# A change to a kernel

A Trainium2 kernel in raw Bass. Each change is traced through the code before it is run; then its result is given, and at the end why.

## The kernel

This version passes the check below. Parts that the changes do not touch are left out, as marked.

~~~python
import concourse.bass as bass
from concourse import mybir
from contextlib import ExitStack
def gnn_stack_kernel(
    nc, x, src, dst, edge_attr, W0, root, gamma, beta, W_l, W_r, att, bias1,
    gW0, gb0, gW1, gb1, gW2, gb2, W3, b3, out,
):
    fp32 = mybir.dt.float32
    bf16 = mybir.dt.bfloat16
    i32 = mybir.dt.int32
    ALU = mybir.AluOpType
    ACT = mybir.ActivationFunctionType
    AX = mybir.AxisListType.X
    P = 128
    N, F = x.shape
    E = src.shape[0]
    D = edge_attr.shape[1]
    KS = W0.shape[0]
    T = (N + P - 1) // P
    TF = N // P
    NR = N - TF * P
    J = 4
    S = 8
    SD = 4
    GE = J * P
    NG = -(-E // (GE * S)) * S
    IT = NG // S
    NB = -(-NG * J // P)
    CH = NB * P
# ... lines 30 to 35 left out
    BIG = 1.0e30
# ... lines 37 to 41 left out
    dst_rows = nc.dram_tensor("dst_rows", (CH * P,), fp32).ap()
    bounds_dram = nc.dram_tensor("bounds_dram", (NB * P // J * 2,), i32).ap()
    ctx = ExitStack()
    with ctx:
        def sb(name, shape, dt=fp32):
            return ctx.enter_context(nc.sbuf_tensor(name, shape, dt))
        def pb(name, cols):
            return ctx.enter_context(nc.psum_tensor(name, [P, cols], fp32))
        def sem(name):
            return ctx.enter_context(nc.semaphore(name))
        X = sb("X", [P, T * F])
        H = sb("H", [P, T * F])
        A = sb("A", [P, T * F])
        R = sb("R", [P, T * F])
        Q = sb("Q", [P, T * 3 * F], bf16)
        Xv, Hv, Av, Rv = (a[:, :].rearrange("p (t f) -> p t f", f=F) for a in (X, H, A, R))
        Qv = Q[:, :].rearrange("p (t s f) -> p t s f", s=3, f=F)
        srci = sb("srci", [P, CH], i32)
        dstf = sb("dstf", [P, CH])
        idx_ring = sb("idx_ring", [P, S * J], i32)
        gath = sb("gath", [P, S * J * P])
        bounds = sb("bounds", [1, NB * P // J * 2], i32)
        gath_spline = gath[:, :].rearrange("p (s j c) -> p s j c", s=S, j=J)[:, :, :, 0:F]
        gath_gat = gath[:, :].rearrange("p (s j c) -> p s j c", s=S, j=J)
        gath_sum = gath[:, :].bitcast(bf16).rearrange("p (s j c) -> p s j c", s=S, j=J)[:, :, :, 0:3 * F]
        ident = sb("ident", [P, P])
        ones = sb("ones", [P, P])
        iota_row = sb("iota_row", [P, P])
        tile_base = sb("tile_base", [P, T])
        node_no = sb("node_no", [P, T])
# ... lines 72 to 74 left out
        w_spline = sb("w_spline", [P, KS // 2 * F])
# ... lines 76 to 82 left out
        att_mat = sb("att_mat", [P, P])
        stage = sb("stage", [P, TG * P])
        hT = sb("hT", [P, TG * P])
        cnt = sb("cnt", [P, T])
        rdeg = sb("rdeg", [P, T])
        dinv = sb("dinv", [P, T])
        mx = sb("mx", [P, T])
        den = sb("den", [P, T])
# ... lines 91 to 97 stand in the diff
        raw_dst = A[:, 0:NB * P].bitcast(i32).rearrange("p (b e) -> p b e", b=NB)
        raw_src = A[:, NB * P:2 * NB * P].bitcast(i32).rearrange("p (b e) -> p b e", b=NB)
        rawf_dst = A[:, 2 * NB * P:3 * NB * P].rearrange("p (b e) -> p b e", b=NB)
        raw_att = R[:, 0:NB * P * D].rearrange("p (b e) -> p b e", b=NB)
# ... lines 102 to 123 stand in the diff
        raw_clear = sem("raw_clear")
        pool_const = sem("pool_const")
        pool_step = sem("pool_step")
        rows_float = sem("rows_float")
        rows_stored = sem("rows_stored")
# ... lines 129 to 132 left out
        bounds_loaded = sem("bounds_loaded")
        link_sem = sem("link_sem")
        node_act = sem("node_act")
        node_vec = sem("node_vec")
        layer_in = sem("layer_in")
# ... lines 138 to 145 stand in the diff
        bn_sum = sem("bn_sum")
        table_rows = sem("table_rows")
        table_ready = sem("table_ready")
        staged = sem("staged")
        prod_t = sem("prod_t")
# ... lines 151 to 154 left out
        idx_ready = [sem(f"idx_ready{s}") for s in range(S)]
        gathered = [sem(f"gathered{s}") for s in range(S)]
        slot_free = [sem(f"slot_free{s}") for s in range(S)]
        bc_ready = [sem(f"bc_ready{s}") for s in range(SD)]
        bc_free = [sem(f"bc_free{s}") for s in range(SD)]
# ... lines 160 to 181 stand in the diff
        block = ctx.enter_context(nc.Block())
        SPLINE, GAT, GCN, SAGE = 0, 1, 2, 5
        G_ROOT, G_GAT, G_GCN, G_SAGE = 0, NT, 2 * NT, 5 * NT
        def vec(k, cols=F):
            return vecs[:, k * F:k * F + cols]
        def over_tiles(ap):
            return ap.unsqueeze(1).to_broadcast([P, T, F])
        def over_features(ap):
            return ap.unsqueeze(2).to_broadcast([P, T, F])
        def wait_apart(eng, register, semaphore, target):
            eng.reg_mov(register, target)
            eng.wait_ge(loaded_edges, 16 * 9)
            eng.wait_ge(semaphore, register)
        def group_bounds(eng, i, regs):
            eng.load(regs, bounds[0:1, bass.ds(i * 2 * S, 2 * S)])
        def tiles(eng, regs, s):
# ... lines 198 to 203 stand in the diff
            for raw, lst in ((raw_dst, dst), (raw_src, src)):
                full = EB * P * P
                sp.dma_start(raw[:, 0:EB, :], lst[0:full].rearrange("(b r e) -> r b e", b=EB, r=P)).then_inc(loaded_edges, 16)
                sp.dma_start(raw[0:ER, EB, :], lst[full:full + ER * P].rearrange("(r e) -> r e", e=P)).then_inc(loaded_edges, 16)
                sp.dma_start(raw[ER:ER + 1, EB, 0:EL], lst[full + ER * P:E].rearrange("(r e) -> r e", r=1)).then_inc(loaded_edges, 16)
            ea = edge_attr.rearrange("e d -> (e d)")
            full = EB * P * P * D
            sp.dma_start(raw_att[:, 0:EB, :], ea[0:full].rearrange("(b r e) -> r b e", b=EB, r=P)).then_inc(loaded_edges, 16)
            sp.dma_start(raw_att[0:ER, EB, :], ea[full:full + ER * P * D].rearrange("(r e) -> r e", r=ER)).then_inc(loaded_edges, 16)
            sp.dma_start(raw_att[ER:ER + 1, EB, 0:EL * D], ea[full + ER * P * D:E * D].rearrange("(r e) -> r e", r=1)).then_inc(loaded_edges, 16)
            sp.dma_start(Xv[:, 0:TF, :], x[0:TF * P, :].rearrange("(t p) f -> p t f", p=P)).then_inc(loaded_nodes, 16)
            sp.dma_start(Xv[0:NR, TF, :], x[TF * P:N, :]).then_inc(loaded_nodes, 16)
            sp.wait_ge(rows_float, 1)
            sp.dma_start(dst_rows.rearrange("(b r e) -> r b e", b=NB, r=P), rawf_dst).then_inc(rows_stored, 16)
            sp.wait_ge(bounds_ready, 1)
# ... lines 219 to 228 stand in the diff
                            sp.wait_ge(bc_free[s % SD], i * (S // SD) + (s // SD + 1))
                            row = dst_rows[bass.ds(i * (S * GE) + s * GE, GE)]
                            sp.dma_start(dst_bc[:, s % SD, :],
# ... lines 232 to 253 stand in the diff
            sp.wait_ge(stored, 32)
        @block.gpsimd
        def _(pool):
            nc.gpsimd.memset(ident[:, :], 0.0).then_inc(pool_step, 1)
            nc.gpsimd.memset(ones[:, :], 1.0).then_inc(pool_step, 1)
            nc.gpsimd.iota(iota_row[:, :], [[1, P]], base=0, channel_multiplier=0,
                           allow_small_or_imprecise_dtypes=True).then_inc(pool_step, 1)
            nc.gpsimd.iota(tile_base[:, :], [[P, T]], base=0, channel_multiplier=0,
                           allow_small_or_imprecise_dtypes=True).then_inc(pool_step, 1)
            nc.gpsimd.iota(node_no[:, :], [[P, T]], base=0, channel_multiplier=1,
                           allow_small_or_imprecise_dtypes=True).then_inc(pool_step, 1)
            pool.wait_ge(pool_step, 5)
            nc.gpsimd.affine_select(out=ident[:, :], in_=ident[:, :], compare_op=ALU.not_equal, fill=1.0,
                                    base=0, pattern=[[-1, P]], channel_multiplier=1).then_inc(pool_const, 1)
            pool_count = pool.alloc_register("pool_count")
            def edge_pass(table, dest, done, tables_stored):
                wait_apart(pool, pool_count, table_ready, tables_stored)
                with pool.Fori(0, IT) as i:
                    for s in range(S):
                        wait_apart(pool, pool_count, idx_ready[s], (i + done + 1) * 16)
                        for j in range(J):
                            nc.gpsimd.indirect_dma_start(
                                out=dest[:, s, j, :], out_offset=None, in_=table,
                                in_offset=bass.IndirectOffsetOnAxis(ap=idx_ring[:, s * J + j:s * J + j + 1], axis=0),
                            ).then_inc(gathered[s], 16)
# ... lines 279 to 284 left out
        def _(act):
# ... lines 286 to 307 left out
            def stage_tiles(parts, first):
                K = sum(p.shape[2] for p in parts)
                to = stage[:, 0:TG * K].rearrange("p (t k) -> p t k", k=K)
                with act.Fori(0, NT) as i:
                    act.wait_ge(prod_t, i + (first + 1))
                    at = 0
                    for part in parts:
                        k = part.shape[2]
                        nc.scalar.activation(to[:, :, at:at + k], part[:, bass.ds(i * TG, TG), :], ACT.Copy).then_inc(staged, 1)
                        at += k
            regs = [act.alloc_register(f"act_bound{k}") for k in range(2 * S)]
            visit = act.alloc_register("act_visit")
# ... lines 320 to 332 stand in the diff
            node_step(bn[:, 3 * F:4 * F], bn[:, 3 * F:4 * F], ACT.Sqrt)
            node_step(H[:, :], H[:, :], ACT.Exp)
            layernorm_steps()
# ... lines 336 to 355 stand in the diff
                stage_tiles([Hv], layer * NT + G_GCN)
                act.wait_ge(split_ask, layer * 2 + 1)
                nc.scalar.activation(Qv[:, :, 0, :], Rv, ACT.Copy).then_inc(split_done, 1)
                act.wait_ge(split_ask, layer * 2 + 2)
                nc.scalar.activation(Qv[:, :, 1, :], Hv, ACT.Copy).then_inc(split_done, 1)
            layernorm_steps()
            node_step(Hv, Qv[:, :, 0, :], ACT.Copy)
            node_step(Rv, Qv[:, :, 1, :], ACT.Copy)
            act.wait_ge(layer_in, 6)
            stage_tiles([Av, Hv], G_SAGE)
        @block.tensor
        def _(pe):
# ... lines 368 to 372 left out
            for n, (rows, k) in enumerate(jobs):
                if n >= 2:
                    pe.wait_ge(set_e, n - 1)
                nc.tensor.transpose(psA[:, (n % 2) * 512:(n % 2) * 512 + P], rows, ident[:, :]).then_inc(set_t, 1)
            nc.tensor.transpose(psB[0:NB, 0:P], cmm[:, 0:NB], ident[:, :]).then_inc(set_t, 1)
            nc.tensor.transpose(psB[0:NB, 512:512 + P], cmm[:, NB:2 * NB], ident[:, :]).then_inc(set_t, 1)
            pe.wait_ge(loaded_params, 16 * 18)
            nc.tensor.transpose(psC[:, 0:F], w3_raw[:, :], ident[0:F, 0:F]).then_inc(set_t, 1)
            pe_count = pe.alloc_register("pe_count")
            def product(K, w, NW, first, parts=1, staged_before=None):
                with pe.Fori(0, NT) as i:
                    wait_apart(pe, pe_count, staged, i * parts + (staged_before + parts))
                    for k in range(TG):
                        ins = nc.tensor.transpose(psA[0:K, k * P:(k + 1) * P], stage[:, k * K:(k + 1) * K], ident[:, :])
                    ins.then_inc(prod_t, 1)
                    pe.wait_ge(prod_te, i + (first + 1))
                    for k in range(TG):
                        ins = nc.tensor.matmul(psB[:, k * NW:(k + 1) * NW], hT[0:K, k * P:(k + 1) * P], w, start=True, stop=True)
                    ins.then_inc(prod_m, 1)
            regs = [pe.alloc_register(f"pe_bound{k}") for k in range(2 * S)]
# ... lines 393 to 446 stand in the diff
                    group_bounds(pe, i, regs)
                    for s in range(S):
                        pe.wait_ge(gathered[s], (i + done + 1) * (16 * J))
                        with tiles(pe, regs, s):
                            pe.reg_add(visit, visit, 1)
                            pe.wait_ge(oh16_ready, visit)
                            for j in range(J):
                                for part in range(3):
                                    ins = nc.tensor.matmul(psD[:, 0:F], oh16v[:, j, :], gath_sum[:, s, j, part * F:(part + 1) * F],
                                                           start=(j == 0 and part == 0), stop=(j == J - 1 and part == 2))
                            ins.then_inc(sum16_ready, 1)
            with pe.Fori(0, 3) as layer:
                wait_apart(pe, pe_count, w_ready, layer + 1)
                with pe.Fori(0, NT) as i:
                    wait_apart(pe, pe_count, staged, layer * NT + i + (2 * NT + 1))
                    for k in range(TG):
                        ins = nc.tensor.transpose(psA[0:F, k * P:(k + 1) * P], stage[:, k * F:(k + 1) * F], ident[:, :])
                    ins.then_inc(prod_t, 1)
                    pe.wait_ge(prod_te, layer * NT + i + (G_GCN + 1))
                    for k in range(TG):
                        ins = nc.tensor.matmul(psB[:, k * F:(k + 1) * F], hT[0:F, k * P:(k + 1) * P], w_cur[:, :], start=True, stop=True)
                    ins.then_inc(prod_m, 1)
# ... lines 469 to 472 left out
        def _(dve):
            chain = [0]
            def link(ins):
                chain[0] += 1
                ins.then_inc(link_sem, 1)
                dve.wait_ge(link_sem, chain[0])
# ... lines 479 to 483 left out
            dve.wait_ge(loaded_edges, 16 * 9)
# ... lines 485 to 490 left out
            for n in range((2 + D) * NB):
# ... lines 492 to 495 left out
                if n < NB:
                    V.tensor_copy(dstf[:, at], ps).then_inc(set_e, 1)
# ... lines 498 to 503 left out
            link(V.tensor_scalar(hat[:, :, :, 0], hat[:, :, :, 1], -1.0, 1.0, ALU.mult, ALU.add))
# ... lines 505 to 507 left out
            V.tensor_reduce(bf[:, :, 0], psB[0:NB, 0:P].rearrange("b (g j) -> b g j", j=J), AX, ALU.min)
            link(V.tensor_reduce(bf[:, :, 1], psB[0:NB, 512:512 + P].rearrange("b (g j) -> b g j", j=J), AX, ALU.max))
            link(V.tensor_scalar(bf[:, :, 0], bf[:, :, 0], float(T * P - 1), None, ALU.min))
            link(V.tensor_tensor(bf[:, :, 1], bf[:, :, 1], bf[:, :, 0], ALU.max))
            link(V.tensor_copy(bnd_i[:, :], bnd_f[:, :]))
            link(V.tensor_scalar(bnd_i[:, :], bnd_i[:, :], 7, None, ALU.arith_shift_right))
# ... lines 514 to 519 stand in the diff
            link(V.memset(cnt[:, :], 0.0))
            for semaphore in slot_free + bc_free + [prod_t]:
                V.engine_nop().then_inc(semaphore, 1)
            asked = [0]
            def ask_act(ins):
                asked[0] += 1
                ins.then_inc(node_vec, 1)
                dve.wait_ge(node_act, asked[0])
            def layernorm_relu():
                link(V.tensor_reduce(s1[:, :], Xv, AX, ALU.add))
                link(V.tensor_scalar(s1[:, :], s1[:, :], 1.0 / F, None, ALU.mult))
                ask_act(V.tensor_tensor(Rv, Xv, over_features(s1[:, :]), ALU.subtract))
                link(V.tensor_reduce(s2[:, :], Hv, AX, ALU.add))
                ask_act(V.tensor_scalar(s2[:, :], s2[:, :], 1.0 / F, EPS, ALU.mult, ALU.add))
                link(V.reciprocal(s2[:, :], s2[:, :]))
                return V.scalar_tensor_tensor(Hv, Rv, 0.0, over_features(s2[:, :]), ALU.max, ALU.mult)
            regs = [dve.alloc_register(f"dve_bound{k}") for k in range(2 * S)]
            visit = dve.alloc_register("dve_visit")
            dve.reg_mov(visit, 0)
            def free_slot(s):
                V.engine_nop().then_inc(slot_free[s], 1)
            dve.wait_ge(loaded_nodes, 32)
            layernorm_relu().then_inc(table_rows, 1)
# ... lines 543 to 548 stand in the diff
                    col = i * (S * J) + s * J
                    h3 = hat[:, bass.ds(col, J), :, :]
                    V.tensor_tensor(hat2, h3[:, :, 1, :].unsqueeze(3).to_broadcast([P, J, 2, 2]),
                                    h3[:, :, 0, :].unsqueeze(2).to_broadcast([P, J, 2, 2]), ALU.mult).then_inc(hat2_ready, 1)
                    dve.wait_ge(hat2_ready, i * S + (s + 1))
                    V.tensor_tensor(hat8, h3[:, :, 2, :].unsqueeze(3).to_broadcast([P, J, 2, 4]),
                                    hat2.rearrange("p j a b -> p j (a b)").unsqueeze(2).to_broadcast([P, J, 2, 4]),
# ... lines 556 to 574 stand in the diff
                    V.tensor_copy(hT[0:K, :], psA[0:K, 0:TG * P]).then_inc(prod_te, 1)
                    dve.wait_ge(prod_m, i + first + 1)
                    evac(i)
            link(V.engine_nop())
            link(V.tensor_scalar(s1[:, :], cnt[:, :], 1.0, None, ALU.max))
            V.reciprocal(rdeg[:, :], s1[:, :])
            ask_act(V.tensor_scalar(s2[:, :], cnt[:, :], 1.0, None, ALU.add))
            V.reciprocal(dinv[:, :], s2[:, :])
            link(V.engine_nop())
            link(V.tensor_tensor(Av, Av, over_features(rdeg[:, :]), ALU.mult))
            def root_out(i):
                at = Av[:, bass.ds(i * TG, TG), :]
                V.tensor_tensor(at, at, psB[:, 0:TG * F].rearrange("p (t f) -> p t f", f=F), ALU.add)
            product_steps(G_ROOT, F, root_out)
            link(V.engine_nop())
            V.tensor_reduce(bn[:, 0:F], Av.rearrange("p t f -> p f t"), AX, ALU.add).then_inc(bn_ask, 1)
# ... lines 591 to 595 left out
            V.tensor_reduce(bn[:, F:2 * F], Hv.rearrange("p t f -> p f t"), AX, ALU.add).then_inc(bn_ask, 1)
# ... lines 597 to 604 left out
            link(V.scalar_tensor_tensor(A[:, :], A[:, :], 0.0, H[:, :], ALU.max, ALU.add))
            link(V.scalar_tensor_tensor(X[:, :], A[:, :], -1.0, X[:, :], ALU.add, ALU.add))
            layernorm_relu().then_inc(layer_in, 1)
            def gat_out(i):
                ps = psB[:, 0:TG * 2 * F].rearrange("p (t a f) -> p t a f", a=2, f=F)
                V.tensor_copy(Av[:, bass.ds(i * TG, TG), :], ps[:, :, 0, :])
                V.tensor_copy(Rv[:, bass.ds(i * TG, TG), :], ps[:, :, 1, :])
            product_steps(G_GAT, F, gat_out)
            V.engine_nop().then_inc(table_rows, 1)
            link(V.engine_nop())
            link(V.tensor_tensor(H[:, :], A[:, :], R[:, :], ALU.add))
            link(V.scalar_tensor_tensor(H[:, :], H[:, :], SLOPE, H[:, :], ALU.mult, ALU.max))
            link(V.tensor_tensor(Hv, Hv, over_tiles(vec(ATT)), ALU.mult))
# ... lines 618 to 651 stand in the diff
            link(V.tensor_tensor(X[:, :], X[:, :], A[:, :], ALU.add))
            link(V.tensor_tensor(Xv, Xv, over_tiles(vec(B1)), ALU.add))
            layernorm_relu().then_inc(layer_in, 1)
            dve.reg_mov(visit, 0)
            def sum_pass():
                with dve.Fori(0, IT) as i:
                    group_bounds(dve, i, regs)
                    for s in range(S):
                        col = i * (S * J) + s * J
                        with tiles(dve, regs, s) as t:
                            dve.reg_add(visit, visit, 1)
                            V.scalar_tensor_tensor(oh16v, iota_row[:, :].unsqueeze(1).to_broadcast([P, J, P]),
                                                   tile_base[:, bass.ds(t, 1)],
                                                   dstf[:, bass.ds(col, J)].unsqueeze(2).to_broadcast([P, J, P]),
                                                   ALU.add, ALU.is_equal).then_inc(oh16_ready, 1)
                            dve.wait_ge(sum16_ready, visit)
# ... lines 668 to 670 left out
            with dve.Fori(0, 3) as layer:
                count = [0]
                def layer_link(ins):
                    count[0] += 1
                    ins.then_inc(layer_sem, 1)
                    dve.wait_ge(layer_sem, layer * LINKS + count[0])
                V.tensor_copy(w_cur[:, :], w_gcn[:, bass.ds(layer * F, F)]).then_inc(w_ready, 1)
# ... lines 678 to 682 left out
                V.engine_nop().then_inc(split_ask, 1)
                dve.wait_ge(split_done, layer * 2 + 1)
                V.tensor_tensor(Hv, Rv, Qv[:, :, 0, :], ALU.subtract).then_inc(split_ask, 1)
                dve.wait_ge(split_done, layer * 2 + 2)
# ... lines 687 to 699 left out
            V.tensor_tensor(Qv[:, :, 2, :], Rv, Qv[:, :, 1, :], ALU.subtract).then_inc(table_rows, 1)
# ... lines 701 to 704 left out
            V.tensor_tensor(Av, Av, over_features(rdeg[:, :]), ALU.mult).then_inc(layer_in, 1)
# ... lines 706 to 709 left out
            V.engine_nop().then_inc(out_ready, 1)
# ... lines 711 to 728 left out
~~~

## The check

Each version is built for the chip and then run in the instruction-level simulator with its race detector on. The run must end, and the outputs must be finite and agree with the reference within bounds. A version can fail by a data race, a semaphore race, a deadlock, NaN or inf, wrong values, a read of memory that it has not written, or a refusal by the build. The simulator fills memory that was never written with NaN and refuses most reads of bytes that still belong to an earlier tile.

## Change 1, to the kernel above

~~~diff
--- before.py
+++ after.py
@@ -91,7 +91,6 @@
         s1 = sb("s1", [P, T])
         s2 = sb("s2", [P, T])
         bn = sb("bn", [P, 4 * F])
-        small = sb("small", [P, 8])
         cmm = sb("cmm", [P, 2 * NB])
         bnd_f = sb("bnd_f", [NB, 2 * P // J])
         bnd_i = sb("bnd_i", [NB, 2 * P // J], i32)
@@ -102,22 +101,37 @@
         rawf_src = H[:, 0:NB * P].rearrange("p (b e) -> p b e", b=NB)
         wmin = H[:, NB * P:2 * NB * P].rearrange("p (b e) -> p b e", b=NB)
         hat = Q[:, 0:NG * J * D * 4].bitcast(fp32).rearrange("p (c d w) -> p c d w", d=D, w=2)
-        z = R[:, 0:J * KS * F].rearrange("p (j k f) -> p j k f", j=J, k=KS)
-        o = J * KS * F
+        z = R[:, 0:2 * J * KS * F].rearrange("p (w j c) -> p w j c", w=2, j=J)
+        o = 2 * J * KS * F
         oh32 = R[:, o:o + GE].rearrange("p (j n) -> p j n", j=J)
-        zt = R[:, o + GE:o + 2 * GE]
-        hat2 = R[:, o + 2 * GE:o + 2 * GE + 4 * J].rearrange("p (j a b) -> p j a b", a=2, b=2)
-        hat8 = R[:, o + 2 * GE + 4 * J:o + 2 * GE + 12 * J].rearrange("p (j a b) -> p j a b", a=2, b=4)
+        zs = R[:, o + GE:o + 2 * GE]
+        zt = R[:, o + 2 * GE:o + 3 * GE]
+        o += 3 * GE
+        hat2 = R[:, o:o + 4 * J].rearrange("p (j a b) -> p j a b", a=2, b=2)
+        hat8 = R[:, o + 4 * J:o + 12 * J].rearrange("p (j a b) -> p j a b", a=2, b=4)
         Q32 = Q[:, :].bitcast(fp32)
         dst_bc = Q32[:, 0:SD * GE].rearrange("p (s e) -> p s e", s=SD)
-        oT, neg, sT, em, pr, prT = (Q32[:, (SD + k) * GE:(SD + k + 1) * GE] for k in range(6))
-        xr_t = Q32[:, (SD + 6) * GE:(SD + 6) * GE + P].rearrange("p (a f) -> p a f", a=2)
+        o = SD * GE
+        oT = Q32[:, o:o + 4 * GE]
+        neg = Q32[:, o + 4 * GE:o + 5 * GE]
+        sT = Q32[:, o + 5 * GE:o + 7 * GE]
+        o += 7 * GE
+        em, pr, prT = (Q32[:, o + k * GE:o + (k + 1) * GE] for k in range(3))
+        xr_t = Q32[:, o + 3 * GE:o + 3 * GE + P].rearrange("p (a f) -> p a f", a=2)
+        floor = sb("floor", [P, 1])
+        neg_max = sb("neg_max", [P, 1])
+        diff = sb("diff", [P, 1])
+        gmax = sb("gmax", [P, 1])
+        edge_count = sb("edge_count", [P, 4])
+        decay = sb("decay", [P, 4])
+        row_sum = sb("row_sum", [P, 4])
         oh16 = sb("oh16", [P, GE], bf16)
         oh16v = oh16[:, :].rearrange("p (j n) -> p j n", j=J)
         psA = pb("psA", 1024)
         psB = pb("psB", 1024)
-        psC = pb("psC", 512)
-        psD = pb("psD", 512)
+        psCD = pb("psCD", 1024)
+        psC, psD = psCD[:, 0:512], psCD[:, 512:1024]
+        psE = pb("psE", 1024)
         loaded_edges = sem("loaded_edges")
         loaded_nodes = sem("loaded_nodes")
         loaded_params = sem("loaded_params")
@@ -138,8 +152,6 @@
         layer_sem = sem("layer_sem")
         split_ask = sem("split_ask")
         split_done = sem("split_done")
-        mask_ready = sem("mask_ready")
-        att_sum = sem("att_sum")
         oh16_ready = sem("oh16_ready")
         sum16_ready = sem("sum16_ready")
         bn_ask = sem("bn_ask")
@@ -160,22 +172,29 @@
         hat2_ready = sem("hat2_ready")
         hat8_ready = sem("hat8_ready")
         z_ready = sem("z_ready")
+        oh_ready = [sem(f"oh_ready{j}") for j in range(J)]
+        oh_used = [sem(f"oh_used{j}") for j in range(J)]
+        zs_ready = sem("zs_ready")
+        zsT_ready = sem("zsT_ready")
         zt_ready = sem("zt_ready")
-        zt_moved = sem("zt_moved")
-        oh_ready = sem("oh_ready")
-        sum_ready = sem("sum_ready")
+        spline_sum = sem("spline_sum")
+        spline_added = sem("spline_added")
+        mask_ready = sem("mask_ready")
         xr_ready = sem("xr_ready")
         s_ready = sem("s_ready")
-        relu_ready = sem("relu_ready")
-        copy_ready = sem("copy_ready")
+        sT_ready = sem("sT_ready")
         e_ready = sem("e_ready")
+        neg_ready = sem("neg_ready")
         gmax_ready = sem("gmax_ready")
         new_max = sem("new_max")
         diff_ready = sem("diff_ready")
-        scale_ready = sem("scale_ready")
+        max_kept = sem("max_kept")
         p_ready = sem("p_ready")
         pT_ready = sem("pT_ready")
         pT_moved = sem("pT_moved")
+        att_sum = sem("att_sum")
+        att_added = sem("att_added")
+        visits_init = sem("visits_init")
         layer_done = sem("layer_done")
         out_ready = sem("out_ready")
         stored = sem("stored")
@@ -198,6 +217,21 @@
             lo = eng.snap(regs[2 * s], min_val=0, max_val=T - 1)
             hi = eng.snap(regs[2 * s + 1], min_val=1, max_val=T)
             return eng.Fori(lo, hi)
+        def registers(eng, name, n):
+            regs = [eng.alloc_register(f"{name}{k}") for k in range(n)]
+            for r in regs:
+                eng.reg_mov(r, 0)
+            return regs
+        def shift(eng, regs, value):
+            for k in range(len(regs) - 1, 0, -1):
+                eng.reg_mov(regs[k], regs[k - 1])
+            eng.reg_mov(regs[0], value)
+        def turn(eng, reg, step, size):
+            eng.reg_alu(reg, reg, step, ALU.add)
+            eng.reg_alu(reg, reg, size - 1, ALU.bitwise_and)
+        def ring(eng, reg, width, size):
+            return bass.ds(eng.snap(reg, min_val=0, max_val=size - width), width)
+        LAG = 4
         @block.sync
         def _(sp):
             sp.wait_ge(raw_clear, 1)
@@ -219,10 +253,10 @@
             sp.dma_start(bounds_dram.rearrange("(b g) -> b g", b=NB), bnd_i[:, :]).then_inc(bounds_stored, 16)
             sp.wait_ge(bounds_stored, 16)
             sp.dma_start(bounds[:, :], bounds_dram.rearrange("(a g) -> a g", a=1)).then_inc(bounds_loaded, 16)
-            def edge_pass(done, with_dst=False):
+            def edge_pass(done, early, with_dst=False):
                 with sp.Fori(0, IT) as i:
                     for s in range(S):
-                        sp.wait_ge(slot_free[s], i + (done + 1))
+                        sp.wait_ge(slot_free[s], i + (done + 1 + (early if s >= LAG else 0)))
                         sp.dma_start(idx_ring[:, s * J:(s + 1) * J],
                                      srci[:, bass.ds(i * (S * J) + s * J, J)]).then_inc(idx_ready[s], 16)
                         if with_dst:
@@ -232,22 +266,22 @@
                                          row.rearrange("(a e) -> a e", a=1).to_broadcast([P, GE])).then_inc(bc_ready[s % SD], 16)
             sp.wait_ge(table_rows, 1)
             sp.dma_start(spline_tab.rearrange("(t p) f -> p t f", p=P), Hv).then_inc(table_ready, 16)
-            edge_pass(SPLINE * IT)
+            edge_pass(SPLINE * IT, 1)
             sp.wait_ge(table_rows, 2)
             rows = gat_tab.rearrange("(t p) (a f) -> p t a f", p=P, a=2)
             for a in range(2):
                 sp.dma_start(rows[:, :, a, :], Av).then_inc(table_ready, 16)
             sp.wait_ge(rows_stored, 16)
-            edge_pass(GAT * IT, with_dst=True)
+            edge_pass(GAT * IT, 2, with_dst=True)
             split_rows = sum_tab.rearrange("(t p) c -> p t c", p=P)
             Qrows = Q[:, :].rearrange("p (t c) -> p t c", t=T)
             with sp.Fori(0, 3) as layer:
                 sp.wait_ge(table_rows, layer + 3)
                 sp.dma_start(split_rows, Qrows).then_inc(table_ready, 16)
-                edge_pass(layer * IT + GCN * IT)
+                edge_pass(layer * IT + GCN * IT, 2)
             sp.wait_ge(table_rows, 6)
             sp.dma_start(split_rows, Qrows).then_inc(table_ready, 16)
-            edge_pass(SAGE * IT)
+            edge_pass(SAGE * IT, 2)
             sp.wait_ge(out_ready, 1)
             sp.dma_start(out[0:TF * P, :].rearrange("(t p) f -> p t f", p=P), Xv[:, 0:TF, :]).then_inc(stored, 16)
             sp.dma_start(out[TF * P:N, :], Xv[0:NR, TF, :]).then_inc(stored, 16)
@@ -320,13 +354,27 @@
             act.reg_mov(visit, 0)
             layernorm_steps()
             act.wait_ge(bounds_loaded, 16)
+            psum_at = act.alloc_register("act_psum_at")
+            act.reg_mov(psum_at, 0)
+            col = act.alloc_register("act_col")
+            act.reg_mov(col, 0)
+            def spline_visit():
+                act.reg_add(visit, visit, 1)
+                old = ring(act, psum_at, GE, 2 * GE)
+                act.wait_ge(oh_used[J - 1], visit)
+                nc.scalar.activation(edge_count[:, ring(act, col, 1, 4)], psE[:, ring(act, psum_at, 1, GE + 1)], ACT.Copy)
+                nc.scalar.activation(zs, psA[:, old], ACT.Copy).then_inc(zs_ready, 1)
+                act.wait_ge(zsT_ready, visit)
+                nc.scalar.activation(zt, psB[:, 0:GE], ACT.Copy).then_inc(zt_ready, 1)
+                turn(act, psum_at, GE, 2 * GE)
+                turn(act, col, 1, 4)
             with act.Fori(0, IT) as i:
                 group_bounds(act, i, regs)
                 for s in range(S):
                     with tiles(act, regs, s):
-                        act.reg_add(visit, visit, 1)
-                        act.wait_ge(zt_ready, visit)
-                        nc.scalar.activation(zt, psA[:, 0:GE], ACT.Copy).then_inc(zt_moved, 1)
+                        spline_visit()
+            with act.Fori(0, 2):
+                spline_visit()
             node_step(s2[:, :], s2[:, :], ACT.Sqrt)
             stage_tiles([Hv], G_ROOT)
             node_step(A[:, :], H[:, :], ACT.Square)
@@ -336,20 +384,30 @@
             act.wait_ge(layer_in, 1)
             stage_tiles([Hv], G_GAT)
             act.reg_mov(visit, 0)
+            old_at = act.alloc_register("act_old_at")
+            act.reg_mov(old_at, 0)
+            act.reg_mov(col, 3)
+            def gat_visit(t):
+                act.reg_add(visit, visit, 1)
+                act.wait_ge(mask_ready, visit)
+                act.wait_ge(s_ready, visit)
+                nc.scalar.activation(xr_t, Rv[:, bass.ds(t, 1), :].to_broadcast([P, 2, F]), ACT.Copy).then_inc(xr_ready, 1)
+                act.wait_ge(pT_ready, visit)
+                nc.scalar.activation(prT, psC[:, 0:GE], ACT.Copy).then_inc(pT_moved, 1)
+                act.wait_ge(diff_ready, visit)
+                c = ring(act, col, 1, 4)
+                nc.scalar.activation(decay[:, c], diff[:, :], ACT.Exp)
+                nc.scalar.activation(pr, em, ACT.Exp, bias=neg_max[:, :], accum_out=row_sum[:, c]).then_inc(p_ready, 1)
+                nc.scalar.activation(neg, oT[:, ring(act, old_at, GE, 4 * GE)], ACT.Copy, bias=-BIG, scale=BIG).then_inc(neg_ready, 1)
+                turn(act, old_at, GE, 4 * GE)
+                turn(act, col, 1, 4)
             with act.Fori(0, IT) as i:
                 group_bounds(act, i, regs)
                 for s in range(S):
                     with tiles(act, regs, s) as t:
-                        act.reg_add(visit, visit, 1)
-                        act.wait_ge(mask_ready, visit)
-                        nc.scalar.activation(xr_t, Rv[:, bass.ds(t, 1), :].to_broadcast([P, 2, F]), ACT.Copy).then_inc(xr_ready, 1)
-                        act.wait_ge(s_ready, visit)
-                        nc.scalar.activation(sT[0:F, :], psA[0:F, 0:GE], ACT.Relu).then_inc(relu_ready, 1)
-                        act.wait_ge(diff_ready, visit)
-                        nc.scalar.activation(small[:, 3:4], small[:, 2:3], ACT.Exp).then_inc(scale_ready, 1)
-                        nc.scalar.activation(pr, em, ACT.Exp, bias=small[:, 1:2], accum_out=small[:, 4:5]).then_inc(p_ready, 1)
-                        act.wait_ge(pT_ready, visit)
-                        nc.scalar.activation(prT, psC[:, 0:GE], ACT.Copy).then_inc(pT_moved, 1)
+                        gat_visit(t)
+            with act.Fori(0, LAG) as t:
+                gat_visit(t)
             layernorm_steps()
             with act.Fori(0, 3) as layer:
                 act.wait_ge(layer_in, layer + 2)
@@ -393,54 +451,95 @@
             visit = pe.alloc_register("pe_visit")
             pe.reg_mov(visit, 0)
             pe.wait_ge(bounds_loaded, 16)
+            psum_at, sum_at = (pe.alloc_register(f"pe_{n}") for n in ("psum_at", "sum_at"))
+            pe.reg_mov(psum_at, GE)
+            pe.reg_mov(sum_at, 0)
+            def spline_visit(w):
+                pe.reg_add(visit, visit, 1)
+                new = ring(pe, psum_at, GE, 2 * GE)
+                count = ring(pe, psum_at, 1, GE + 1)
+                done = ring(pe, sum_at, F, GE + F)
+                for j in range(J):
+                    pe.wait_ge(oh_ready[j], visit)
+                    nc.tensor.matmul(psA[:, new], oh32[:, j, :], z[:, w, j, :], start=(j == 0), stop=(j == J - 1))
+                    nc.tensor.matmul(psE[:, count], oh32[:, j, :], ones[:, 0:1], start=(j == 0),
+                                     stop=(j == J - 1)).then_inc(oh_used[j], 1)
+                    if j == 0:
+                        pe.wait_ge(zs_ready, visit)
+                        for k in range(KS // 2):
+                            ins = nc.tensor.transpose(psB[:, k * P:(k + 1) * P], zs[:, k * P:(k + 1) * P], ident[:, :])
+                        ins.then_inc(zsT_ready, 1)
+                    if j == 1:
+                        pe.wait_ge(zt_ready, visit)
+                        for k in range(KS // 2):
+                            ins = nc.tensor.matmul(psCD[:, done], zt[:, k * P:(k + 1) * P], w_spline[:, k * F:(k + 1) * F],
+                                                   start=(k == 0), stop=(k == KS // 2 - 1))
+                        ins.then_inc(spline_sum, 1)
+                turn(pe, psum_at, GE, 2 * GE)
+                turn(pe, sum_at, GE, 2 * GE)
+            pe.wait_ge(visits_init, 1)
             with pe.Fori(0, IT) as i:
                 group_bounds(pe, i, regs)
                 for s in range(S):
                     pe.wait_ge(z_ready, i * S + (s + 1))
                     with tiles(pe, regs, s):
-                        pe.reg_add(visit, visit, 1)
-                        pe.wait_ge(oh_ready, visit)
-                        for k in range(KS // 2):
-                            for j in range(J):
-                                ins = nc.tensor.matmul(psA[:, k * P:(k + 1) * P], z[:, j, 2 * k:2 * k + 2, :].rearrange("p a f -> p (a f)"),
-                                                       oh32[:, j, :], start=(j == 0), stop=(j == J - 1))
-                        ins.then_inc(zt_ready, 1)
-                        for j in range(J):
-                            nc.tensor.matmul(psC[:, 0:1], oh32[:, j, :], ones[:, 0:1], start=(j == 0), stop=(j == J - 1))
-                        pe.wait_ge(zt_moved, visit)
-                        for k in range(KS // 2):
-                            ins = nc.tensor.matmul(psD[:, 0:F], zt[:, k * P:(k + 1) * P], w_spline[:, k * F:(k + 1) * F],
-                                                   start=(k == 0), stop=(k == KS // 2 - 1))
-                        ins.then_inc(sum_ready, 1)
+                        spline_visit(s % 2)
+            with pe.Fori(0, 2):
+                spline_visit(0)
             product(F, w_root[:, :], F, G_ROOT, staged_before=0)
             for n in range(2):
                 pe.wait_ge(bn_ask, n + 1)
                 nc.tensor.matmul(psC[:, 0:F], ones[:, :], bn[:, n * F:(n + 1) * F], start=True, stop=True).then_inc(bn_sum, 1)
             product(F, w_gat[:, :], 2 * F, G_GAT, staged_before=NT)
             pe.reg_mov(visit, 0)
+            next_visit = pe.alloc_register("pe_next_visit")
+            pair_at = pe.alloc_register("pe_pair_at")
+            old_at = pe.alloc_register("pe_old_at")
+            onehot_at = pe.alloc_register("pe_onehot_at")
+            pe.reg_mov(pair_at, GE)
+            pe.reg_mov(old_at, 0)
+            pe.reg_mov(onehot_at, GE)
+            slots = registers(pe, "pe_slot", LAG)
+            def gat_visit(s):
+                pe.reg_add(visit, visit, 1)
+                pe.reg_add(next_visit, visit, 1)
+                shift(pe, slots, s * J * P)
+                pair = ring(pe, pair_at, GE, 2 * GE)
+                pe.wait_ge(xr_ready, visit)
+                pe.wait_ge(sT_ready, visit)
+                nc.tensor.matmul(psA[:, pair], xr_t.rearrange("p a f -> p (a f)"), oT[:, ring(pe, onehot_at, GE, 4 * GE)], start=True, stop=False)
+                for j in range(J):
+                    o = pe.snap(pair_at, min_val=0, max_val=GE)
+                    ins = nc.tensor.matmul(psA[:, bass.ds(o + j * P, P)], gath_gat[:, s, j, :], ident[:, :],
+                                           start=False, stop=(j == J - 1))
+                ins.then_inc(s_ready, 1)
+                pe.wait_ge(p_ready, visit)
+                for j in range(J):
+                    ins = nc.tensor.transpose(psC[:, j * P:(j + 1) * P], pr[:, j * P:(j + 1) * P], ident[:, :])
+                ins.then_inc(pT_ready, 1)
+                pe.wait_ge(sT_ready, next_visit)
+                pe.wait_ge(gmax_ready, visit)
+                nc.tensor.matmul(psB[:, 0:GE], att_mat[:, :], sT[:, ring(pe, old_at, GE, 2 * GE)],
+                                 start=True, stop=True).then_inc(e_ready, 1)
+                pe.wait_ge(pT_moved, visit)
+                pe.wait_ge(att_added, visit)
+                for j in range(J):
+                    o = pe.snap(slots[3], min_val=0, max_val=(S - 1) * J * P)
+                    ins = nc.tensor.matmul(psD[:, 0:F], prT[:, j * P:(j + 1) * P], gath[:, bass.ds(o + j * P, F)],
+                                           start=(j == 0), stop=(j == J - 1))
+                ins.then_inc(att_sum, 1)
+                turn(pe, pair_at, GE, 2 * GE)
+                turn(pe, old_at, GE, 2 * GE)
+                turn(pe, onehot_at, GE, 4 * GE)
+            pe.wait_ge(visits_init, 2)
             with pe.Fori(0, IT) as i:
                 group_bounds(pe, i, regs)
                 for s in range(S):
                     pe.wait_ge(gathered[s], (i + (GAT * IT + 1)) * (16 * J))
                     with tiles(pe, regs, s):
-                        pe.reg_add(visit, visit, 1)
-                        pe.wait_ge(xr_ready, visit)
-                        nc.tensor.matmul(psA[:, 0:GE], xr_t.rearrange("p a f -> p (a f)"), oT, start=True, stop=False)
-                        for j in range(J):
-                            ins = nc.tensor.matmul(psA[:, j * P:(j + 1) * P], gath_gat[:, s, j, :], ident[:, :], start=False, stop=(j == J - 1))
-                        ins.then_inc(s_ready, 1)
-                        pe.wait_ge(relu_ready, visit)
-                        pe.wait_ge(copy_ready, visit)
-                        nc.tensor.matmul(psB[:, 0:GE], att_mat[:, :], sT, start=True, stop=True).then_inc(e_ready, 1)
-                        pe.wait_ge(p_ready, visit)
-                        for j in range(J):
-                            ins = nc.tensor.transpose(psC[:, j * P:(j + 1) * P], pr[:, j * P:(j + 1) * P], ident[:, :])
-                        ins.then_inc(pT_ready, 1)
-                        pe.wait_ge(pT_moved, visit)
-                        for j in range(J):
-                            ins = nc.tensor.matmul(psD[:, 0:F], prT[:, j * P:(j + 1) * P], gath_gat[:, s, j, 0:F],
-                                                   start=(j == 0), stop=(j == J - 1))
-                        ins.then_inc(att_sum, 1)
+                        gat_visit(s)
+            with pe.Fori(0, LAG):
+                gat_visit(0)
             pe.reg_mov(visit, 0)
             def sum_pass(done):
                 with pe.Fori(0, IT) as i:
@@ -514,6 +613,8 @@
             V.tensor_scalar(bi[:, :, 1], bi[:, :, 1], 1, None, ALU.add).then_inc(bounds_ready, 1)
             dve.wait_ge(set_t, (2 + D) * NB + 3)
             V.tensor_copy(w3[:, :], psC[:, 0:F])
+            V.memset(floor[0:F, :], 0.0)
+            V.memset(floor[F:P, :], -3.0e38)
             V.tensor_scalar(att_mat[0:F, :], att_col[0:F, 0:1].to_broadcast([F, P]), 1.0 - SLOPE, None, ALU.mult)
             V.tensor_scalar(att_mat[F:P, :], att_col[F:P, 0:1].to_broadcast([F, P]), SLOPE, None, ALU.mult)
             V.tensor_scalar(pad_mask[:, :], node_no[:, T - 1:T], float(N), None, ALU.is_lt)
@@ -543,6 +644,35 @@
             dve.wait_ge(rows_stored, 16)
             link(V.memset(A[:, :], 0.0))
             dve.wait_ge(bounds_loaded, 16)
+            V.memset(edge_count[:, :], 0.0)
+            for a in (psA, psCD, psE):
+                V.memset(a[:, :], 0.0)
+            for semaphore in oh_used + [spline_sum]:
+                V.engine_nop().then_inc(semaphore, 1)
+            V.engine_nop().then_inc(visits_init, 1)
+            then = registers(dve, "dve_tile", 5)
+            sum_at, cnt_at = (dve.alloc_register(f"dve_{n}") for n in ("sum_at", "cnt_at"))
+            dve.reg_mov(sum_at, GE)
+            dve.reg_mov(cnt_at, 3)
+            def spline_visit(t, chunk_col):
+                dve.reg_add(visit, visit, 1)
+                shift(dve, then, t)
+                for j in range(J):
+                    dve.wait_ge(oh_used[j], visit)
+                    if chunk_col is None:
+                        V.memset(oh32[:, j, :], 0.0).then_inc(oh_ready[j], 1)
+                    else:
+                        V.tensor_scalar(oh32[:, j, :], iota_row[:, :], tile_base[:, bass.ds(t, 1)],
+                                        dstf[:, bass.ds(chunk_col + j, 1)], ALU.add, ALU.is_equal).then_inc(oh_ready[j], 1)
+                dve.wait_ge(spline_sum, visit)
+                u = dve.snap(then[2], min_val=0, max_val=T - 1)
+                o_t, c_t = Av[:, bass.ds(u, 1), :], cnt[:, bass.ds(u, 1)]
+                V.tensor_tensor(o_t, o_t, psCD[:, ring(dve, sum_at, F, GE + F)].unsqueeze(1), ALU.add).then_inc(spline_added, 1)
+                V.tensor_tensor(c_t, c_t, edge_count[:, ring(dve, cnt_at, 1, 4)], ALU.add)
+                turn(dve, sum_at, GE, 2 * GE)
+                turn(dve, cnt_at, 1, 4)
+            def give_back(s):
+                free_slot((s - LAG) % S)
             with dve.Fori(0, IT) as i:
                 group_bounds(dve, i, regs)
                 for s in range(S):
@@ -556,19 +686,17 @@
                                     ALU.mult).then_inc(hat8_ready, 1)
                     dve.wait_ge(hat8_ready, i * S + (s + 1))
                     dve.wait_ge(gathered[s], (i + 1) * (16 * J))
-                    V.tensor_tensor(z, gath_spline[:, s, :, :].unsqueeze(2).to_broadcast([P, J, KS, F]),
+                    V.tensor_tensor(z[:, s % 2, :, :].rearrange("p j (k f) -> p j k f", f=F),
+                                    gath_spline[:, s, :, :].unsqueeze(2).to_broadcast([P, J, KS, F]),
                                     hat8.rearrange("p j a b -> p j (a b)").unsqueeze(3).to_broadcast([P, J, KS, F]),
                                     ALU.mult).then_inc(z_ready, 1)
                     with tiles(dve, regs, s) as t:
-                        dve.reg_add(visit, visit, 1)
-                        V.scalar_tensor_tensor(oh32, iota_row[:, :].unsqueeze(1).to_broadcast([P, J, P]),
-                                               tile_base[:, bass.ds(t, 1)],
-                                               dstf[:, bass.ds(col, J)].unsqueeze(2).to_broadcast([P, J, P]),
-                                               ALU.add, ALU.is_equal).then_inc(oh_ready, 1)
-                        dve.wait_ge(sum_ready, visit)
-                        V.tensor_tensor(Av[:, bass.ds(t, 1), :], Av[:, bass.ds(t, 1), :], psD[:, 0:F].unsqueeze(1), ALU.add)
-                        V.tensor_tensor(cnt[:, bass.ds(t, 1)], cnt[:, bass.ds(t, 1)], psC[:, 0:1], ALU.add)
-                    free_slot(s)
+                        spline_visit(t, col)
+                    give_back(s)
+            with dve.Fori(0, 2) as t:
+                spline_visit(t, None)
+            for s in range(LAG):
+                give_back(s)
             def product_steps(first, K, evac):
                 with dve.Fori(0, NT) as i:
                     dve.wait_ge(prod_t, i + (first + 2))
@@ -618,34 +746,67 @@
             V.memset(den[:, :], 1.0)
             link(V.tensor_reduce(mx[:, :], Hv, AX, ALU.add))
             dve.wait_ge(table_ready, 48)
+            V.memset(neg, -BIG)
+            for a in (psA, psB, psCD):
+                V.memset(a[:, :], 0.0)
+            V.memset(pr, 0.0)
+            V.memset(decay[:, :], 1.0)
+            V.memset(row_sum[:, :], 0.0)
+            V.memset(oT, 0.0)
+            for semaphore in (s_ready, sT_ready, e_ready, p_ready, neg_ready, att_sum):
+                V.engine_nop().then_inc(semaphore, 1)
+            V.engine_nop().then_inc(visits_init, 1)
+            link(V.engine_nop())
             dve.reg_mov(visit, 0)
+            for r in then:
+                dve.reg_mov(r, 0)
+            onehot_at, old_at, col4 = (dve.alloc_register(f"dve_{n}") for n in ("onehot_at", "old_at", "col4"))
+            dve.reg_mov(onehot_at, GE)
+            dve.reg_mov(old_at, 0)
+            dve.reg_mov(col4, 1)
+            def gat_visit(t, row):
+                dve.reg_add(visit, visit, 1)
+                shift(dve, then, t)
+                onehot, old = ring(dve, onehot_at, GE, 4 * GE), ring(dve, old_at, GE, 2 * GE)
+                if row is None:
+                    V.tensor_scalar(oT[:, onehot], dst_bc[:, 0, :], -2.0, None, ALU.is_equal).then_inc(mask_ready, 1)
+                else:
+                    V.tensor_scalar(oT[:, onehot], row, node_no[:, bass.ds(t, 1)], None, ALU.is_equal).then_inc(mask_ready, 1)
+                dve.wait_ge(s_ready, visit)
+                V.tensor_scalar(sT[:, old], psA[:, old], floor[:, 0:1], None, ALU.max).then_inc(sT_ready, 1)
+                dve.wait_ge(loaded_edges, 16 * 9)
+                dve.wait_ge(neg_ready, visit)
+                dve.wait_ge(e_ready, visit)
+                V.tensor_tensor_reduce(out=em, in0=psB[:, 0:GE], in1=neg, scale=1.0,
+                                       scalar=-3.0e38, op0=ALU.add, op1=ALU.max, accum_out=gmax[:, :]).then_inc(gmax_ready, 1)
+                dve.wait_ge(gmax_ready, visit)
+                m_t = mx[:, bass.ds(dve.snap(then[2], min_val=0, max_val=T - 1), 1)]
+                V.tensor_scalar(neg_max[:, :], gmax[:, :], m_t, -1.0, ALU.max, ALU.mult).then_inc(new_max, 1)
+                dve.wait_ge(new_max, visit)
+                V.tensor_tensor(diff[:, :], m_t, neg_max[:, :], ALU.add).then_inc(diff_ready, 1)
+                dve.wait_ge(att_sum, visit)
+                u = dve.snap(then[4], min_val=0, max_val=T - 1)
+                c = ring(dve, col4, 1, 4)
+                l_t, o_t = den[:, bass.ds(u, 1)], Av[:, bass.ds(u, 1), :]
+                V.scalar_tensor_tensor(l_t, l_t, decay[:, c], row_sum[:, c], ALU.mult, ALU.add)
+                V.scalar_tensor_tensor(o_t, o_t, decay[:, c], psD[:, 0:F].unsqueeze(1), ALU.mult, ALU.add).then_inc(att_added, 1)
+                dve.wait_ge(diff_ready, visit)
+                V.tensor_scalar(m_t, neg_max[:, :], -1.0, None, ALU.mult).then_inc(max_kept, 1)
+                turn(dve, onehot_at, GE, 4 * GE)
+                turn(dve, old_at, GE, 2 * GE)
+                turn(dve, col4, 1, 4)
             with dve.Fori(0, IT) as i:
                 group_bounds(dve, i, regs)
                 for s in range(S):
                     dve.wait_ge(bc_ready[s % SD], (i * (S // SD) + (s // SD + 1)) * 16)
-                    row = dst_bc[:, s % SD, :]
                     with tiles(dve, regs, s) as t:
-                        dve.reg_add(visit, visit, 1)
-                        node = node_no[:, bass.ds(t, 1)]
-                        V.tensor_scalar(neg, row, node, -BIG, ALU.not_equal, ALU.mult)
-                        V.tensor_scalar(oT, row, node, None, ALU.is_equal).then_inc(mask_ready, 1)
-                        dve.wait_ge(s_ready, visit)
-                        V.tensor_copy(sT[F:P, :], psA[F:P, 0:GE]).then_inc(copy_ready, 1)
-                        dve.wait_ge(loaded_edges, 16 * 9)
-                        dve.wait_ge(e_ready, visit)
-                        V.tensor_tensor_reduce(out=em, in0=psB[:, 0:GE], in1=neg, scale=1.0, scalar=-3.0e38,
-                                               op0=ALU.add, op1=ALU.max, accum_out=small[:, 0:1]).then_inc(gmax_ready, 1)
-                        dve.wait_ge(gmax_ready, visit)
-                        m_t, l_t, o_t = mx[:, bass.ds(t, 1)], den[:, bass.ds(t, 1)], Av[:, bass.ds(t, 1), :]
-                        V.tensor_scalar(small[:, 1:2], small[:, 0:1], m_t, -1.0, ALU.max, ALU.mult).then_inc(new_max, 1)
-                        dve.wait_ge(new_max, visit)
-                        V.tensor_tensor(small[:, 2:3], m_t, small[:, 1:2], ALU.add).then_inc(diff_ready, 1)
-                        dve.wait_ge(att_sum, visit)
-                        V.tensor_scalar(m_t, small[:, 1:2], -1.0, None, ALU.mult)
-                        V.scalar_tensor_tensor(l_t, l_t, small[:, 3:4], small[:, 4:5], ALU.mult, ALU.add)
-                        V.scalar_tensor_tensor(o_t, o_t, small[:, 3:4], psD[:, 0:F].unsqueeze(1), ALU.mult, ALU.add)
+                        gat_visit(t, dst_bc[:, s % SD, :])
                     V.engine_nop().then_inc(bc_free[s % SD], 1)
-                    free_slot(s)
+                    give_back(s)
+            with dve.Fori(0, LAG) as t:
+                gat_visit(t, None)
+            for s in range(LAG):
+                give_back(s)
             link(V.engine_nop())
             link(V.reciprocal(s1[:, :], den[:, :]))
             link(V.tensor_tensor(Av, Av, over_features(s1[:, :]), ALU.mult))
~~~

### Trace

1. Hunks in order.
- `small` goes.
- `z` doubles (index `w`), `zs` is added, `oT` becomes four blocks and `sT` two. New small SBUF tensors appear. `psC`/`psD` become halves of `psCD`, and `psE` is new.
- Semaphores: `oh_ready[j]`, `oh_used[j]`, `zs_ready`, `zsT_ready`, `spline_sum`, `spline_added`, `sT_ready`, `neg_ready`, `max_kept`, `att_added`, `visits_init`.
- Helpers `registers`, `shift`, `turn`, `ring`; `LAG = 4`.
- SP: the `slot_free` target gains `early` for s >= 4.
- ACT, PE and DVE: both edge passes are pipelined, with 2 drain visits (spline) and 4 (GAT).

2. Space. `psA`, `psB`, `psCD`, `psE` at 1024 fp32 columns are two 2 KiB banks each: 8 banks, exactly PSUM. `xr_t` with a=2 in P columns gives F=64. GE=512, and four 128-column pieces in `zt` give KS=8. `R` then needs 4096+1536+48=5680 columns, and `Q32` needs 2048+3584+1536+128=7296. T is not printed, so the fit cannot be formed.

3. Slot counts. Do the `early` targets match? All slots start at 1. `give_back(0)` frees slot 4, so at i=0 slot 4 needs 2 and has 1+1. Slot 0 at i=1 needs 2, given at s=4. After the pass, slots 4–7 hold IT+2 and slots 0–3 hold IT+1. GAT needs IT+3 on slot 4 at i=0, met by its first `give_back`. At GCN slots 4–7 hold 2·IT+3, the target. This closes.

4. Spline data flow. PE visit v writes `psA` and `psE` in bank v mod 2. ACT visit v waits `oh_used[J - 1]` >= v, which is PE visit v-1, and reads the other bank; visit 1 reads the memset bank 0. PE visit v then transposes `zs` and sums visit v-1 into `psCD`. DVE visit v waits `spline_sum` >= v (PE v-1), so it adds the sum of visit v-2 into `then[2]`. `sum_at` starts at GE for DVE and 0 for PE: DVE visit 2 reads offset 0, written by PE visit 1. `cnt_at` visit 3 reads column 1, written by ACT visit 2 with the count of visit 1. Indices close.

5. Spline reuse across engines. `z[w]` is rewritten two chunks later, after at least one visit waited on all `oh_used[j]`. PE visit v+1 overwrites the `psCD` bank DVE visit v reads; it waits `oh_ready[1]` >= v+1, posted by a DVE instruction behind that add. `psB` is guarded by `zt_ready`, `zs` by `oh_used[3]`, and `zt` by `zsT_ready`. These close.

6. Spline reuse on DVE itself. Visit v issues `V.tensor_tensor(o_t, o_t, psCD[...], ALU.add).then_inc(spline_added, 1)` and the `c_t` add. If visit v+1 has the same `then[2]`, it reads those bytes. Which wait covers this? In visit v+1 the waits are `oh_used[j]` >= v+1 and `spline_sum` >= v+1. Both are met by PE visit v, which needs only `oh_ready[j]` >= v and the ACT steps of visit v. Those one-hots were issued before the adds of visit v. No printed wait names `spline_added`. The removed code was different: the next visit waited `sum_ready`, which needed a one-hot issued after the add.

7. Can two consecutive visits add to one tile with nothing between? At a chunk boundary `dve.wait_ge(hat2_ready, ...)` waits on a DVE instruction behind the adds, which covers them. In the drain `with dve.Fori(0, 2) as t` no such wait exists. Visits V, V+1, V+2 add tiles of V-2, V-1 and V. NG is rounded up to a multiple of 8, and the lower bound is clamped by `float(T * P - 1)`, then the upper raised to it. Empty trailing groups, or sorted edges, therefore give tile T-1 in succession, though the padding values stand in unprinted lines. A chunk of three or more tiles after one ending in its first tile does the same. In those cases `Av` and `cnt` are read after write on DVE with no semaphore; only the one-hot writes or memsets stand between.

8. What this means. The Trainium skill (VectorE page) says its DRAIN does not make a same-engine read-after-write safe, and that a semaphore or one intervening DVE op removes the measured staleness. Here at least four ops intervene, so values would likely be right on silicon; the detector, though, looks for an ordering. The printed code links every other direct DVE dependence (`link`, `hat2_ready`, `gmax_ready`). This suspicion stays open against the change.

9. GAT scores. DVE starts `onehot_at` at GE, as PE does; ACT reads from 0, one visit behind. PE visit 1 writes `psA` at GE; DVE visit 1 reads the zeroed half. `sT_ready` starts at 1, so PE visit 2 overwrites half 0 only after DVE visit 1. PE visit v waits `sT_ready` >= v+1 and `gmax_ready` >= v, then writes `psB`. DVE visit v waits `e_ready` >= v, giving scores of v-2, matching `then[2]`. `neg` written by ACT visit v comes from the one-hot of v-1 and is used by DVE visit v+1, also v-2. This closes.

10. GAT softmax and sum. ACT visit v writes decay column (v+2) mod 4; DVE visit v reads column v mod 4, written at v-2, the scores of v-4, matching `then[4]`. PE transposes the p of ACT visit v-1 (scores v-3), matching `slots[3]`. `att_sum` >= v is PE v-1, again v-4. Slot release after s+4 covers PE visit v+3. Here DVE waits on its own `gmax_ready` each visit, so `mx`, `den` and `Av` are ordered; the unwaited `max_kept` is harmless.

11. GAT liveness and first values. PE's `att_added` >= v comes from DVE visit v, whose waits on PE and ACT (`s_ready`, `neg_ready`, `e_ready` and `att_sum` >= v) are met by their visit v-1 plus the initial nops: no cycle. Early visits see `pr`=0, `psB`=0 and `neg`=-BIG, so exp gives 0. `prT` meets gathered slot 0, finite. All engines run 4 drain visits. The first increments come from DVE nops ahead of any other engine's, so the waits are unambiguous.

12. Forecast. Indices, counts and liveness close. The weak place found is the unlinked read-modify-write of `Av` and `cnt` between consecutive spline visits, plainest in the drain. It depends on equal neighbouring tiles and on the detector counting same-engine hazards. A data race is somewhat likelier than a pass.

Verdict before the run: it fails with a data race (chance of passing: 46 in 100).

### Result

The version failed with a data race.

~~~text
RaceCondition: Single-core race (core 0)
READ(A) without proper synchronization with prior op WRITE(A) which is DVE instruction #519, but this READ is only synchronized with DVE instructions through #518.
Prior Instruction I-5519 : DVE TensorTensor out=[dt.float32@A_set:R[DVE_tmp_5524][[6272, 128], [1, 64]]] in=[dt.float32@A_set:R[DVE_tmp_5524][[6272, 128], [1, 64]], dt.float32@psCD_set:R[DVE_tmp_5528][[1024, 128], [1, 64]]] op=AluOpType.add  update:S[spline_added]++1
Current Instruction I-5519 : DVE TensorTensor out=[dt.float32@A_set:R[DVE_tmp_5524][[6272, 128], [1, 64]]] in=[dt.float32@A_set:R[DVE_tmp_5524][[6272, 128], [1, 64]], dt.float32@psCD_set:R[DVE_tmp_5528][[1024, 128], [1, 64]]] op=AluOpType.add  update:S[spline_added]++1
~~~

## Why change 1 failed

Another version passed the same check. Against the failing version:

~~~diff
--- before.py
+++ after.py
@@ -647,7 +647,7 @@
             V.memset(edge_count[:, :], 0.0)
             for a in (psA, psCD, psE):
                 V.memset(a[:, :], 0.0)
-            for semaphore in oh_used + [spline_sum]:
+            for semaphore in oh_used + [spline_sum, spline_added]:
                 V.engine_nop().then_inc(semaphore, 1)
             V.engine_nop().then_inc(visits_init, 1)
             then = registers(dve, "dve_tile", 5)
@@ -665,10 +665,11 @@
                         V.tensor_scalar(oh32[:, j, :], iota_row[:, :], tile_base[:, bass.ds(t, 1)],
                                         dstf[:, bass.ds(chunk_col + j, 1)], ALU.add, ALU.is_equal).then_inc(oh_ready[j], 1)
                 dve.wait_ge(spline_sum, visit)
+                dve.wait_ge(spline_added, visit)
                 u = dve.snap(then[2], min_val=0, max_val=T - 1)
                 o_t, c_t = Av[:, bass.ds(u, 1), :], cnt[:, bass.ds(u, 1)]
-                V.tensor_tensor(o_t, o_t, psCD[:, ring(dve, sum_at, F, GE + F)].unsqueeze(1), ALU.add).then_inc(spline_added, 1)
-                V.tensor_tensor(c_t, c_t, edge_count[:, ring(dve, cnt_at, 1, 4)], ALU.add)
+                V.tensor_tensor(o_t, o_t, psCD[:, ring(dve, sum_at, F, GE + F)].unsqueeze(1), ALU.add)
+                V.tensor_tensor(c_t, c_t, edge_count[:, ring(dve, cnt_at, 1, 4)], ALU.add).then_inc(spline_added, 1)
                 turn(dve, sum_at, GE, 2 * GE)
                 turn(dve, cnt_at, 1, 4)
             def give_back(s):
@@ -807,6 +808,9 @@
                 gat_visit(t, None)
             for s in range(LAG):
                 give_back(s)
+            dve.reg_add(visit, visit, 1)
+            dve.wait_ge(loaded_edges, 16 * 9)
+            dve.wait_ge(neg_ready, visit)
             link(V.engine_nop())
             link(V.reciprocal(s1[:, :], den[:, :]))
             link(V.tensor_tensor(Av, Av, over_features(s1[:, :]), ALU.mult))
~~~

The message names one DVE add twice: `V.tensor_tensor(o_t, o_t, psCD[...], ALU.add).then_inc(spline_added, 1)`. It is the same instruction on two trips of a `Fori`, reading `A` bytes it wrote before. The printed code never waits on `spline_added`.

In visit v DVE issues four one-hots, then the `o_t` add, then the `c_t` add. Visit v+1 waits `oh_used[j]` >= v+1 and `spline_sum` >= v+1. With their initial 1, PE visit v meets both, needing nothing on DVE later than the last one-hot of visit v. That is likely #518, with the add as #519. When `then[2]` repeats with no chunk boundary between, the read is unordered. Which trips met is not printed.

The old kernel waited `sum_ready` for a one-hot issued behind the previous adds.

The repair starts `spline_added` at 1, waits for `visit` before the adds, and moves the increment to the `c_t` add, so both `Av` and `cnt` are ordered. That is a cure. The passing version also adds a wait on `neg_ready` after the GAT drain; the message does not concern it.

The deciding rule, from the message, is that DVE issue order alone does not order a read after a write. The Trainium skill's VectorE page says that AWS's compiler also treats such a read as needing a semaphore, but it measured that one intervening DVE op removes the staleness too. Five intervene here, so likely only the checker objects; a chip was not run.

The trace in hindsight. Steps 6 and 7 decided it: they found that no wait names `spline_added` and that `oh_used` and `spline_sum` reach only the one-hots before the adds, which fits the message's #518 and #519.

Equal neighbouring tiles, which step 12 names, are not the only way into the hazard: step 7 missed the pipeline's fill. `registers` zeroes `then`, so visits 1 and 2 both add into tile 0 whatever their own tiles are, and no chunk boundary lies between them when the first chunk has two tiles or more. 

Step 7's claim about empty trailing groups rests on left-out padding lines, and the sorted-edges case on a guess; the message does not say which trips met. Step 8's open doubt, whether the detector counts same-engine hazards, is settled: it does. Step 2's fit can now be formed: the message gives rows of `A` as 6272, so T is 98. `R` needs 5680 of 6272 columns, and `Q32` 7296 of 9408. The `cnt` add, which step 7 also named, is ordered in the passing version by the moved increment.

To carry over. When a loop is software-pipelined and its accumulation moves behind an older visit's result, check that some wait before each read-modify-write is met only after the previous one on the same engine; a semaphore that is incremented but never waited on is a sign to look.
